# A change to a kernel

A Trainium2 kernel in Tile. Each change is traced through the code before it is run; then its result is given, and at the end why.

## The inputs

From the reference program:

~~~python
kernel_name = 'mk_xattn_ffn_d1_seqx_r4_3b9cda'
~~~

The reference program's inputs, by name, type and shape:

~~~text
x: float32 [8, 256, 512]
ctx_2048: float32 [8, 256, 512]
mask_Bx1x2048_fk1: float32 [8, 1, 512]
L0_xattn_Wq: float32 [256, 256]
L0_xattn_bq: float32 [256]
L0_xattn_Wk: float32 [256, 256]
L0_xattn_bk: float32 [256]
L0_xattn_Wv: float32 [256, 256]
L0_xattn_bv: float32 [256]
L0_ffn_router_w: float32 [8, 512]
L0_ffn_shared_gate: float32 [352, 512]
L0_ffn_shared_up: float32 [352, 512]
L0_ffn_shared_down: float32 [512, 352]
L0_ffn_w_gate: float32 [8, 352, 512]
L0_ffn_w_up: float32 [8, 352, 512]
L0_ffn_w_down: float32 [8, 512, 352]
~~~

## The kernel

This version passes the check below. Parts that the changes do not touch are left out, as marked.

~~~python
from collections import deque
from contextlib import ExitStack
import concourse.bass as bass
import concourse.tile as tile
from concourse import mybir
from concourse.masks import make_identity, make_upper_triangular
from concourse._compat import with_exitstack
F32 = mybir.dt.float32
BF16 = mybir.dt.bfloat16
I32 = mybir.dt.int32
AF = mybir.ActivationFunctionType
ALU = mybir.AluOpType
AX = mybir.AxisListType
PSUM = bass.MemoryType.PSUM
P = 128
B, C, T = 8, 256, 512
HEADS, HD = 16, 16
E, I = 8, 352
NKC = T // P
ICH = [(0, 128), (128, 128), (256, 96)]
ECH = [(0, 128), (128, 128), (I - 128, 128)]
BIG = 1.0e6
EPS = 1e-5
NG = 4
NSTEP = 4
NB = B - 1
NS = 2 * B
ROWS = NS * P
NOWHERE = 2 * ROWS
NT = 2 * NS + E - 1
SURE = 2 * 2 * NB - (E - 1)
SIZES = (SURE, NT - SURE)
# ... lines 33 to 38 stand in the diff
    ctx: ExitStack,
    tc: tile.TileContext,
    x: bass.AP,
    src: bass.AP,
    mask: bass.AP,
    Wq: bass.AP,
    bq: bass.AP,
    Wk: bass.AP,
    bk: bass.AP,
    Wv: bass.AP,
    bv: bass.AP,
    router_w: bass.AP,
    shared_gate: bass.AP,
    shared_up: bass.AP,
    shared_down: bass.AP,
    w_gate: bass.AP,
    w_up: bass.AP,
    w_down: bass.AP,
    out: bass.AP,
):
    nc = tc.nc
    ctx.enter_context(tc.manual_schedule())
    def pool(name, bufs, **kw):
        return ctx.enter_context(tc.tile_pool(name=name, bufs=bufs, **kw))
    const = pool("const", 1)
    wts = pool("wts", 1)
    one = pool("one", 1)
    two = pool("two", 2)
    three = pool("three", 3)
    four = pool("four", 4)
    five = pool("five", 5)
    six = pool("six", 6)
    ten = pool("ten", 10)
    dram = pool("dram", 1, space=bass.MemoryType.DRAM)
    ps_s = pool("ps_s", 1, space=PSUM)
    ps_av = pool("ps_av", 1, space=PSUM)
    ps_m = pool("ps_m", 2, space=PSUM)
    ring = deque([1, 2, 0])
    ENDING = [False]
    def bank(shape, dt, name, own=False):
        ring.rotate(-1)
        i = 0 if own else ring[-1]
        if i == 0:
            return ps_m.tile(shape, dt, tag="long", name=name, bufs=1)
        if i in (3, 4):
            return ps_s.tile(shape, dt, tag=f"s{i - 2}", name=name)
        if i == 5:
            return ps_av.tile(shape, dt, tag="av", name=name)
        return ps_m.tile(shape, dt, tag="mm", name=name)
    turn = [0]
    def evacuate(dst, ps):
        turn[0] ^= 1
        if turn[0]:
            nc.vector.tensor_copy(dst, ps)
        else:
            nc.scalar.copy(dst, ps)
    BESIDE = [False]
    def multiply(ps, weights, moving, **flags):
        m = weights.shape[-1]
        step = 32 if BESIDE[0] else P
        for j in range(0, m, step):
            cols = slice(j, min(j + step, m))
            nc.tensor.matmul(ps[cols], weights[:, cols], moving, **flags)
    S = {}
    def load_batch(b):
        mb = one.tile([P, T], F32, tag="mb", name=f"mb{b}")
        nc.sync.dma_start(out=mb, in_=mask[b, 0].partition_broadcast(P))
        ct = one.tile([P, 2, T], F32, tag="ctx", name=f"ctx{b}")
        nc.sync.dma_start(out=ct, in_=src[b].rearrange("(h p) t -> p h t", p=P))
        S[b].update({"mb": mb, "ctx": ct})
    def load_x(b):
        xt = three.tile([P, 2, T], F32, tag="x", name=f"x{b}")
        nc.sync.dma_start(out=xt, in_=x[b].rearrange("(h p) t -> p h t", p=P))
        S[b] = {"x": xt}
    def load_square(W, queue=nc.scalar):
        nat = five.tile([P, 2, C], F32, tag="acc", name="wnat")
        queue.dma_start(out=nat, in_=W.rearrange("(o p) c -> p o c", p=P))
        return nat
    S[0] = {
        "x": three.tile([P, 2, T], F32, tag="x", name="x0"),
# ... lines 119 to 148 left out
    identb = const.tile([P, P], BF16, name="identb")
    before = const.tile([P, P], BF16, name="before")
# ... lines 151 to 156 left out
    wrap = const.tile([P, B * E - 1], F32, name="wrap")
    pack = const.tile([P, PACK3 + PACK8], F32, name="pack")
    so_far = const.tile([P, B, E], F32, name="so_far")
    place0 = const.tile([P, 2, 2], F32, name="place0")
    twice = const.tile([P, P], BF16, name="twice")
    HZ = []
    for i in range(2):
        HZ.append(const.tile([P, I], BF16, name=f"hz{i}"))
    bvb = const.tile([P, C], F32, name="bvb")
    NM = []
    for i in range(2):
        nm = const.tile([P, 32], F32, name=f"nm{i}")
        NM.append(nm)
# ... lines 170 to 172 left out
    zs = dram.tile([2 * ROWS, T], BF16, name="zs")
    ACC = [[dram.tile([P, T], F32, name=f"accd{b}_{tt}") for tt in range(2)] for b in range(NB - 1)]
    scattered, FETCHED, LATE_ROWS, PICKED = {}, [], [], []
    def scatter(to, rows, what, **bounds):
        i = nc.gpsimd.indirect_dma_start(
            to[:, :], bass.IndirectOffsetOnAxis(ap=rows, axis=0), what, None, **bounds
        ).ins
        for j in FETCHED if to is xs else ():
            tc.declare_no_dep(i, j, reason="these tiles hold rows of other batches alone")
        if to is xs and FETCHED:
            LATE_ROWS.append(i)
        for j in PICKED if to is zs else ():
            tc.declare_no_dep(i, j, reason="tiles from here on hold no rows of these tokens")
        before = scattered.setdefault(to.name, [])
        for j in before:
            tc.declare_no_dep(i, j, reason="a row that is written twice gets the same values")
        before.append(i)
    terms = const.tile([P, 2, 2, NG // 2], F32, name="terms")
    def row_terms():
        nc.vector.memset(terms, 0.0)
        for a in range(2):
# ... lines 194 to 196 left out
            nc.vector.tensor_scalar(beta[:, 0, a : a + 1], R0, -BIG, None, ALU.mult)
            nc.vector.tensor_add(beta[:, 1, a : a + 1], R0, R1)
            for R, big in ((R1, -BIG), (R0, BIG)):
                nc.vector.scalar_tensor_tensor(
                    terms[:, 0, a], R.to_broadcast([P, 2]), big, terms[:, 0, a], ALU.mult, ALU.add
# ... lines 202 to 204 left out
    def bias_terms():
# ... lines 206 to 208 left out
        def spread_out():
            for side in range(2):
                for a in range(2):
                    nc.vector.scalar_tensor_tensor(
                        alpha[:, side, a], pt[:, side], mine[:, a : a + 1], terms[:, side, a], ALU.mult, ALU.add
# ... lines 214 to 234 left out
    def weight_thunks():
        def up_rows(W, dst, ic):
            i0, n = ICH[ic]
# ... lines 238 to 245 left out
        def down_rows(W, dst, hc):
            nat = five.tile([P, I], F32, tag="acc", name="wnat")
            nc.sync.dma_start(out=nat, in_=W[hc * P : (hc + 1) * P, :])
            def go():
                pt = ps_m.tile([P, 3, P], F32, tag="mm", name="pt")
                for ic, (i0, n) in enumerate(ICH):
                    nc.tensor.transpose(pt[:n, ic, :], nat[:, i0 : i0 + n], ident)
# ... lines 253 to 256 left out
        def of(gate, up, down, gu, d):
            for m, W in ((0, gate), (1, up)):
                for ic in range(3):
                    yield lambda W=W, m=m, ic=ic: up_rows(W, gu[:, m], ic)
            for hc in range(NKC):
                yield lambda hc=hc: down_rows(down, d, hc)
        todo = list(of(shared_gate, shared_up, shared_down, sguT, sdT))
        ahead = deque()
        def one_more():
            while todo and len(ahead) < 4:
                ahead.append(todo.pop(0)())
# ... lines 268 to 291 left out
    def normal(out, row, stats, engine):
        mv, rs = stats
        off = four.tile([P, 1], F32, tag="off", name="off")
        engine.tensor_scalar(off, mv[:, 0:1], rs, -1.0, ALU.mult, ALU.mult)
        engine.tensor_scalar(out, row, rs, off, ALU.mult, ALU.add)
    def mask_context(b, engine=nc.gpsimd):
# ... lines 298 to 310 left out
    def project_v(b, sc):
# ... lines 312 to 321 left out
        def rows():
            for a in range(2):
                nc.vector.scalar_tensor_tensor(
                    V[:, sc, :, :, 2 * a, :].rearrange("p c j d -> p (c j) d"),
                    by_side(bvb)[:, a], mcol[:, b * 4 + sc : b * 4 + sc + 1], by_side(ps)[:, a],
                    ALU.mult, ALU.add,
                )
        return product, rows
    def whole_v(b, sc):
        product, rows = project_v(b, sc)
        for kc in range(2):
            product(kc)
        rows()
    QK = {}
    EXTRA = {}
    def extra_rows(G, side, engine, which=(0, 1)):
        b, g = divmod(G, NG)
        if True:
            for a in which:
# ... lines 341 to 344 left out
                else:
                    engine.tensor_scalar(t, S[b]["mb"], at, be, ALU.mult, ALU.add)
                EXTRA[G + a, side] = t
    def project_qk(G, side):
# ... lines 349 to 356 left out
        def rows(a):
            t = four.tile([P, T], F32, tag="qk"[side], name=f"{'qk'[side]}{G + a}")
            nc.vector.scalar_tensor_tensor(
                t, ps, mine[:, a : a + 1], EXTRA.pop((G + a, side)), ALU.mult, ALU.add
            )
            QK.setdefault(G + a, [None, None])[side] = t
        return product, rows
    nm_first = three.tile([P, NSTEP, P], F32, tag="e", name="nm_first")
    def row_max(G, tci, half, tag="s1", later=False):
        q, k = QK[G]
        ps = ps_s.tile([P, 2, T], F32, tag=tag, name=tag)
        for jj in range(2):
            r = slice(32 * (2 * half + jj), 32 * (2 * half + jj) + 32)
            nc.tensor.matmul(ps[:, jj, :], q[r, tci * P : (tci + 1) * P], k[r, :], start=True, stop=True)
        if G:
            c0 = 8 * half + tci
            to = NM[G % 2][:, c0 : c0 + 5 : 4]
        else:
            c0 = 64 * half + HD + 2
# ... lines 376 to 400 left out
    def exp_scores(G, sc, half, tag="s2"):
# ... lines 402 to 405 left out
        for jj in range(2):
            r = slice(32 * (2 * half + jj), 32 * (2 * half + jj) + 32)
            nc.tensor.matmul(ps[:, jj, :], k[r, sc * P : (sc + 1) * P], q[r, :], start=True, stop=True)
        home = SPARE.get((G, sc, half))
# ... lines 410 to 417 left out
        ET[G, sc][half] = e
# ... lines 419 to 453 left out
    def residual(b, tt, engine=nc.gpsimd):
# ... lines 455 to 461 left out
    def token_norm(b, tt, engine=nc.gpsimd):
# ... lines 463 to 473 left out
    def turn_tokens(b, tt):
# ... lines 475 to 484 left out
        if b == B - 1:
            round_tokens(b, tt, nc.vector)
    def round_tokens(b, tt, engine=nc.gpsimd):
# ... lines 488 to 493 left out
    def route(b, tts=(0, 1), rows_first=False):
# ... lines 495 to 538 left out
        def left():
            nc.vector.scalar_tensor_tensor(sm("left"), t[0], -2.0, t["w"], ALU.mult, ALU.add)
# ... lines 541 to 544 left out
        def parts():
            t["part"] = part = one.tile([P, 2, n, E], F32, tag=f"r{n}_part", name="part")
            nc.vector.scalar_tensor_tensor(part, both, 0.5, of_choice(t["comb16"]), ALU.mult, ALU.mult)
# ... lines 548 to 567 left out
        def rows():
# ... lines 569 to 587 left out
        of = lambda f, i: lambda: f(i)
        pick = lambda i: [of(best, i), of(hit, i), of(ranked, i)]
        chain = [
            logits, largest, shift, total, share_of, weights, *pick(0),
            of(first, 0), of(only, 0), left, *pick(1), of(first, 1), of(only, 1),
        ]
        places = [count, counted, rows, place]
# ... lines 595 to 617 left out
    def expert_map(part):
        n = NB + part
# ... lines 620 to 624 left out
        def sm(nm, k=B):
# ... lines 626 to 629 left out
        def ceiling():
            nc.vector.tensor_scalar(sm("to", B + 1)[:, 1 : n + 1], t["c"][:, :n], P / 2 - 0.5, ROUND, ALU.add, ALU.add)
        def tiles():
            to = t["to"][:, 1 : n + 1]
            nc.vector.tensor_scalar(to, to, ROUND, 1.0 / P, ALU.subtract, ALU.mult)
        def floor():
            nc.vector.tensor_scalar(sm("f", 1)[:, 0], t["c"][:, n - 1], P / 2 - 0.5, ROUND, ALU.subtract, ALU.add)
        def whole():
            f = t["f"][:, 0]
            nc.vector.tensor_scalar(f, f, ROUND, 1.0 / P, ALU.subtract, ALU.mult)
# ... lines 640 to 644 left out
            nc.vector.tensor_copy(t["to"][:, 0], M["done"])
        def fresh():
            nc.vector.tensor_sub(sm("d")[:, :n], t["to"][:, 1 : n + 1], t["to"][:, :n])
        def upto_each():
            t["part"] = three.tile([P, B, E, E], F32, tag="extra", name="part")
# ... lines 650 to 659 left out
        def shifts():
            g = sm("c")[:, :n]
            nc.vector.scalar_tensor_tensor(g, every(base0), 1.0 / P, t["to"][:, 1 : n + 1], ALU.mult, ALU.add)
# ... lines 663 to 685 left out
        def packed():
            t["rhs"] = rhs = one.tile([P, PACK3 + PACK8], BF16, tag="m_rhs", name="rhs")
            nc.vector.tensor_scalar(rhs[:, :PACK3], pack[:, :PACK3], t["r"][:, :1], None, ALU.mult)
            nc.vector.tensor_scalar(rhs[:, PACK3:], pack[:, PACK3:], t["r"][:, 1:], None, ALU.mult)
# ... lines 690 to 697 left out
        def counted(x):
            nc.vector.tensor_scalar(x, x, float(SURE), None, ALU.min)
# ... lines 700 to 704 left out
        def covered():
# ... lines 706 to 710 left out
        first = [held, ceiling, tiles] + ([floor, whole, limited] if part == 0 else [begun, limited])
        if part == 0:
            split = [lambda: (not_taken(), taken(), covered(), done())]
# ... lines 714 to 720 left out
    def expert_tiles():
        XT, HT = {}, {}
        AHEAD = 3
        ROW, NAMED, EIGHT, WHO = ([], []), ([], []), ([], []), {}
        of_part = lambda t: (1, t - SURE) if t >= SURE else (0, t)
        def fetch(t):
# ... lines 727 to 733 left out
            loads = [nc.sync.dma_start_transpose(out=XT[t], in_=xs[bass.ds(row, P), :T]).ins]
            WHO[t] = ten.tile([P, 4], BF16, tag="who", name="who")
            queue = nc.sync
            if NAMED[part] and t % 2:
                queue, row = nc.scalar, row_in(NAMED[part], i)
            loads.append(queue.dma_start(out=WHO[t], in_=xs[bass.ds(row, P), T : T + 4]).ins)
            if part == 0:
                for i in loads:
                    for j in LATE_ROWS:
                        tc.declare_no_dep(i, j, reason="this tile holds rows of other batches alone")
# ... lines 744 to 754 left out
        def numbers(what, n, engine, top):
            why = "experts and rows are bounded where they are counted"
# ... lines 757 to 760 left out
            return v
        def experts(part):
            EIGHT[part].extend(numbers(M["e", part], (SIZES[part] + 7) // 8, mybir.EngineType.PE, 8**8 - 1))
        def weights_of(t, W, n, at):
            per, cols = W
            if (t, per) not in FIRST:
                find(t, per)
            return cols[:, bass.ds(FIRST[t, per] + at, n)]
        def find(t, per):
            part, i = of_part(t)
            v, i = EIGHT[part][i // 8], i % 8
            first = nc.tensor.to_reg(((v // 8**i) % 8 if i else v % 8) * per)
            FIRST[t, per] = nc.tensor.snap(
                first, min_val=0, max_val=(E - 1) * per, guaranteed_mod_val=0, out_of_modulus=per
            )
        def gate_up_of(t):
            xT = XT.pop(t)
            pg = bank([P, I], F32, "eg")
            pu = bank([P, I], F32, "eu")
            for m, ps in ((0, pg), (1, pu)):
                for kc in range(NKC):
                    if (m, kc) == (1, NKC - 1) and 0 < t:
                        find(t - 1, DN[0])
                    nc.tensor.matmul(
                        ps, xT[:, kc, :], weights_of(t, GU, I, (m * NKC + kc) * I),
                        start=(kc == 0), stop=(kc == NKC - 1),
                    )
            th = two.tile([P, I], F32, tag="th", name="eth")
            nc.scalar.activation(th, pg, AF.Tanh, scale=0.5)
            nc.vector.scalar_tensor_tensor(HZ[t % 2], th, 1.0, pu, ALU.add, ALU.mult)
            fetch(t + AHEAD)
        def turn_h(t):
            ps = bank([P, 3, P], BF16, "pht")
            for ic, (i0, n) in enumerate(ECH):
                nc.tensor.transpose(ps[:, ic, :], HZ[t % 2][:, i0 : i0 + n], identb)
            HT[t] = two.tile([P, 3, P], BF16, tag="hT", name="hT")
            evacuate(HT[t], ps)
        def down_of(t):
            ht = HT.pop(t)
            ps = bank([P, T], F32, "ey")
            for ic in range(3):
                nc.tensor.matmul(ps, ht[:, ic, :], weights_of(t, DN, T, ic * T), start=(ic == 0), stop=(ic == 2))
            who = WHO.pop(t)
            y = late("mb", 2)[:, t % 6, :] if t % 6 < 2 else late("xm")[:, t % 6 - 2, :]
            nc.scalar.activation(y, ps, AF.Copy, scale=who[:, 2:4].bitcast(F32))
            scatter(zs, who[:, :2].bitcast(I32), y, bounds_check=2 * ROWS - 1, oob_is_err=False)
        def stream(first, end):
            todo = []
            for t in range(first, end + 2):
                if t < end:
                    todo.append((1.3, lambda t=t: gate_up_of(t)))
                if first + 2 <= t:
                    todo.append((0.7, lambda t=t: down_of(t - 2)))
                if first + 1 <= t <= end:
                    todo.append((0.2, lambda t=t: turn_h(t - 1)))
            return todo
        return lambda: [fetch(t) for t in range(AHEAD)], named, experts, stream(0, NT)
    def give_back():
        halves = [(b, tt) for b in range(B) for tt in range(2)][:NS]
        room = deque(
            [four.tile([P, T], F32, tag=tag, name="again") for tag in "qk" for _ in range(3)]
        )
        for _ in range(3):
            e = three.tile([P, 2, T], F32, tag="e", name="again2")
            room.extend(e[:, i, :] for i in range(2))
        byrow = zs.rearrange("(r c) t -> r c t", c=2)
        Z = []
        def rooms(pool, tag, n, tiles=1):
            for _ in range(tiles):
                z = pool.tile([P, n, 2, T], BF16, tag=tag, name="z_" + tag)
                Z.extend(z[:, j] for j in range(n))
        def all_rooms():
            rooms(two, "V", 3, 2)
            rooms(three, "extra", 1, 3)
            rooms(two, "xT", 2)
            rooms(three, "x", 2, 2)
            rooms(five, "acc", 1)
        def again(b, tt):
            S[b]["acc", tt] = a = room.popleft()
            nc.gpsimd.dma_start(out=a, in_=ACC[b][tt])
# ... lines 841 to 847 stand in the diff
            for c in range(2):
                nc.vector.tensor_add(a, a, Z[n][:, c, :])
        def store(n, queue):
            b, tt = halves[n]
            queue.dma_start(out=out[b, tt * P : (tt + 1) * P, :], in_=S[b]["acc", tt])
        return (
            deque(lambda of=of: again(*of) for of in halves[: 2 * (NB - 1)]),
            results, add, store, lambda n, c: Z[n][:, c, :],
        )
    def shared_units(b, own):
        s, t = S[b], {}
        n = ICH[2][1]
        more = E if b < B - 1 else 0
        def product(ps, m, ic, more=0):
            i0, n = ICH[ic]
            return [
                lambda kc=kc: multiply(
                    ps, sguT[:, m, kc, i0 : i0 + n + more], s["xT"][:, kc, :], start=(kc == 0), stop=(kc == NKC - 1)
                )
                for kc in range(NKC)
            ]
        def gate():
            th = two.tile([P, 2, C], F32, tag="th", name="th")
            nc.scalar.activation(th, t[0], AF.Tanh, scale=0.5)
            t["th"] = th
        def first(ic=slice(0, 2)):
            nc.vector.scalar_tensor_tensor(t["h"][:, ic, :], t["th"][:, ic, :], 1.0, t[1][:, ic, :], ALU.add, ALU.mult)
        def rest(m):
            if m == 0:
                t["h"] = one.tile([P, 3, C], F32, tag="hs", name="h")
                t["gu"] = bank([P, 2, C], F32, "pgu", own)
                return product(t["gu"][:n, m, :], m, 2)
            return product(t["gu"][: n + more, m, :], m, 2, more)
        def last():
            th = two.tile([P, C], F32, tag="th", name="th")
            nc.scalar.activation(th[:n, :], t["gu"][:n, 0, :], AF.Tanh, scale=0.5)
            nc.vector.scalar_tensor_tensor(t["h"][:n, 2, :], th[:n, :], 1.0, t["gu"][:n, 1, :], ALU.add, ALU.mult)
            if more:
                s["logT"] = logT = one.tile([E, C], F32, tag="logT", name="logT")
                nc.scalar.copy(logT, t["gu"][n : n + E, 1, :])
        def part(m, ic):
            if ic == 0:
                t[m] = bank([P, 2, C], F32, "pg" if m == 0 else "pu", own)
            return product(t[m][:, ic, :], m, ic)
        def fine(begin, end=None):
            todo = []
            def go(kc):
                if kc == 0:
                    todo.extend(begin())
                todo[kc]()
                if kc == NKC - 1 and end:
                    end()
# ... lines 900 to 906 stand in the diff
                    t["y"] = bank([P, T], F32, "psy", b != NB - 1)
# ... lines 908 to 914 stand in the diff
                return
            halfway = own and tt == 1 and b < NB - 1
            if half == 1 and (ic == 2 or ic == 1 and halfway):
                acc = s["acc", tt]
                if halfway:
                    cols = slice((ic - 1) * T // 2, ic * T // 2)
                else:
                    cols = slice(0, T)
                nc.vector.scalar_tensor_tensor(acc[:, cols], t["y"][:, cols], 0.5, acc[:, cols], ALU.mult, ALU.add)
                if ic == 2 and b < NB - 1:
                    nc.sync.dma_start(out=ACC[b][tt], in_=acc)
            elif ic == 2 and half is None:
                acc = s["acc", tt]
                nc.vector.scalar_tensor_tensor(acc, t["y"], 0.5, acc, ALU.mult, ALU.add)
                if b < NB - 1:
                    nc.sync.dma_start(out=ACC[b][tt], in_=acc)
        def final(tt):
            acc, y = s["acc", tt], t["y", tt]
            for c in range(2):
                nc.tensor.matmul(y, twice, own_results(2 * b + tt, c), start=False, stop=(c == 1))
            for i, queue in enumerate((nc.sync, nc.scalar)):
                cols = slice(i * T // 2, (i + 1) * T // 2)
                nc.vector.scalar_tensor_tensor(acc[:, cols], y[:, cols], 0.5, acc[:, cols], ALU.mult, ALU.add)
                queue.dma_start(out=out[b, tt * P : (tt + 1) * P, cols], in_=acc[:, cols])
        units = (
            fine(lambda: rest(0)) + fine(lambda: rest(1), last)
            + fine(lambda: part(0, 0)) + fine(lambda: part(0, 1), gate)
            + fine(lambda: part(1, 0)) + fine(lambda: part(1, 1), (lambda: first(1)) if own else first)
            + (
# ... lines 944 to 950 stand in the diff
    last = B * NG
    LEAD = 2
    STEPS = 8 * NG
    SHARED = [
        (10, 1), (11, 3), *((n, 1) for n in range(12, 25)), (25, 2), (26, 1), *((n, 1) for n in range(29, 32)),
        *((STEPS + n, 1) for n in range(5)), (STEPS + 5, 2), (STEPS + 6, 1), (STEPS + 7, 3), (STEPS + 8, 1),
        (STEPS + 9, 1),
    ]
    SOONER = [(n, 1 + n % 2 * 2) for n in range(10, 22)]
    FIRST_ROWS = [
# ... lines 961 to 967 stand in the diff
        *((STEPS + n, 1) for n in range(12, 16)),
    ]
    def spread(plan, items, at):
        items = [go[1] if isinstance(go, tuple) else go for go in items]
        for n, count in at:
            while len(plan) <= n:
                plan.append([])
            for _ in range(count):
                plan[n].append(items.pop(0))
        assert not items
    def busy(n, into=None):
        for _ in range(n):
            nc.tensor.transpose(into or idle, ident, ident)
    idle = ps_av.tile([P, P], F32, tag="av", name="idle")
    def square(nat, dst, scale, *where):
        pt = turn_square(nat, *where).rearrange("p k (c o) -> p k c o", c=2)
        if scale == 1.0:
            nc.scalar.copy(dst, pt)
        else:
            nc.scalar.mul(dst, pt, scale)
    s0 = S[0]
    s0["xm"] = one.tile([P, 2, T], F32, tag="xm", name="xm0")
    def shifted(i):
        mv, rs = s0["stats", i]
        nc.vector.scalar_tensor_tensor(
            s0["xm"][:, i, :], s0["x"][:, i, :], mv[:, 0:1], s0["mb"], ALU.subtract, ALU.mult
        )
    def scaled(i):
        nc.scalar.mul(s0["xm"][:, i, :], s0["xm"][:, i, :], s0["stats", i][1])
    row_terms()
    busy(9)
    spread_out = bias_terms()
    ps = ps_m.tile([P, T], F32, tag="mm", name="psm")
    nc.tensor.matmul(ps, top, mrow, start=True, stop=True)
    nc.scalar.copy(s0["mb"], ps)
    start_stats(0, 0)
    spread_out()
    shifted(0)
    extra_rows(0, 0, nc.scalar, (0,))
    busy(2)
    square(wq_nat, WqT, 0.25, ps_s, "s2")
    start_stats(0, 1)
    scaled(0)
    shifted(1)
    busy(3)
    square(wk_nat, WkT, 1.0, ps_s, "s1")
    extra_rows(0, 1, nc.scalar, (0,))
    busy(6)
    nc.vector.tensor_scalar(s0["xm"][:, 1, :], s0["xm"][:, 1, :], s0["stats", 1][1], None, ALU.mult)
    mask_context(0, nc.vector)
    q_part, q_rows = project_qk(0, 0)
    k_part, k_rows = project_qk(0, 1)
    q_part(0)
    busy(2)
    q_part(1)
    q_rows(0)
    for kc in range(2):
        k_part(kc)
    k_rows(0)
    extra_rows(0, 0, nc.scalar, (1,))
    extra_rows(0, 1, nc.scalar, (1,))
    wv = turn_square(wv_nat, ps_s, "s2")
    busy(5)
    nc.scalar.copy(WvT, wv)
    q_rows(1)
    k_rows(1)
    for nm in (nm_first, *NM):
        nc.gpsimd.memset(nm, 0.0)
    for e in range(E):
        nc.gpsimd.memset(rank[:, e : e + 1], float(E - e))
    nc.gpsimd.tensor_copy(identb, ident)
    make_upper_triangular(nc, before, 1.0, diag=False)
    nc.gpsimd.memset(onesb, 1.0)
    nc.gpsimd.memset(upto, 0.0)
    for e in range(E):
        nc.gpsimd.memset(base0[:, e : e + 1], float(ROWS * e))
        nc.gpsimd.memset(upto[:, e, : e + 1], 1.0)
    for i in range(8):
        nc.gpsimd.memset(eights[:, i : i + 1], float(8**i))
    for i in range(3):
        nc.gpsimd.memset(thirds[:, i : i + 1], float(P**i))
    nc.gpsimd.iota(spot, [[SURE, 2]], channel_multiplier=1, allow_small_or_imprecise_dtypes=True)
# ... lines 1050 to 1052 left out
    mnat = five.tile([B * 4, P], F32, tag="acc", name="mnat")
    nc.sync.dma_start(out=mnat, in_=mask.rearrange("b o (c p) -> (b o c) p", p=P))
    mcol = const.tile([P, B * 4], F32, name="mcol")
    mturn = const.tile([P, B * BLOCKS], F32, name="mturn")
# ... lines 1057 to 1062 left out
    for r in range(8):
# ... lines 1064 to 1068 left out
        if r == 0:
            pt = ps_m.tile([P, B * 4], F32, tag="long", name="pt", bufs=1)
            nc.tensor.transpose(pt, mnat, ident[: B * 4, : B * 4])
# ... lines 1072 to 1094 left out
            in_=blank.rearrange("p (o t) -> p o t", o=1).to_broadcast([P, r1 - r0, WIDE]),
        )
    clears = [(1.0, lambda i=i: clear(i)) for i in range(E * PIECES)]
    FFN = {
        0: {4: residual, 6: token_stats, 7: token_norm, 9: turn_tokens, 14: round_tokens},
        2: {6: residual, 7: token_stats, 8: token_norm, 9: turn_tokens, 10: round_tokens},
    }
    LAST_FFN = {3: residual, 5: token_stats}
    LATER, NEWV = {}, {}
    SPARE.update({(last - 2, 3, 0): "x", (last - 1, 1, 0): "x", (last - 1, 3, 0): "V"})
    V_AT = {
        21: [(0, 0), (0, 1), (0, 2)], 23: [(1, 0), (1, 1)], 24: [(1, 2)],
        27: [(2, 0), (2, 1), (2, 2), (3, 0)], 28: [(3, 1), (3, 2)],
    }
    later = []
    extra_rows(2, 0, nc.gpsimd)
    project = {}
    def project_pair(G):
        at = 8 * (G - 2)
        sides = {}
        def put(n, go):
            project.setdefault(at + n, []).append(go)
        def part(n, side, kc):
            def go():
                if kc == 0:
                    sides[side] = project_qk(G, side)
                sides[side][0](kc)
            put(n, go)
        def rows(n, side, a):
            put(n, lambda: sides[side][1](a))
        extra = lambda n, side: put(n, lambda: extra_rows(G, side, nc.gpsimd))
        def whole(side, places):
            for kc, n in enumerate(places[:2]):
                part(n, side, kc)
            for a, n in enumerate(places[2:]):
                rows(n, side, a)
        if G == 2:
            whole(0, (1, 1, 1, 2))
            extra(1, 1)
            whole(1, (3, 3, 3, 4))
        elif G % 4 == 2:
            extra(-5, 0)
            whole(0, (-3, -1, -1, 0))
            extra(1, 1)
            whole(1, (1, 3, 3, 8))
        else:
            extra(-5, 1)
            whole(1, (-3, -1, -1, 0))
            extra(1, 0)
            whole(0, (1, 3, 3, 4))
    for G in range(2, last, 2):
        project_pair(G)
    for b in range(B):
        plan = later + [[] for _ in range(STEPS - len(later))]
        if b == 0:
            spread(plan, clears, [(n, 1) for n in range(8, 45) if n % 8 != 4])
            spread(plan, weights, [(11, 1), (13, 1), (15, 1), (27, 1), (29, 1), (31, 1)])
        if 1 <= b <= 4:
            for n in range(6):
                plan[5 * n + 1].append(casts.pop(0))
        if 2 <= b <= 5:
            for n in range(6):
                plan[(9, 12, 16, 20, 25, 28)[n]].append(turns.pop(0))
        if b == 1:
            plan[14].append(packing)
        if b == NB - 1:
            for n in range(4):
                plan[4 * n + 18].append(lambda n=n: nc.gpsimd.memset(dT[: 3 * P - I, 2 * n : 2 * n + 2, 2], 0.0))
        if 0 < b < B - 1:
            spread(plan, route(b - 1), ROUTE)
            units, early = shared_units(b - 1, True)
            spread(plan, units, SHARED)
            plan[28].append(early)
        elif b == B - 1:
            units, early = shared_units(b - 1, True)
            spread(plan, units[:24], SOONER)
            plan[20].append(early)
            units = units[24:]
            first_rows = route(b - 1, rows_first=True)
            row_map, numbers_of, covered = expert_map(0)
# ... lines 1175 to 1181 stand in the diff
            plan[29] += [lambda: divide(last - 2), lambda: experts(0)]
            plan[26] += [lambda: token_norm(b, 0, nc.vector)]
        later = plan[STEPS:]
        plan = plan[:STEPS]
        for g in range(NG):
            G = NG * b + g
            for h in range(8):
                st, half = divmod(h, 2)
                short = G == 0 and h < 6
                R = 8 * (G + 1) + h + LEAD - short
                if (G or h) and R // 8 < last:
                    row_max(R // 8, (R % 8) // 2, R % 2)
                largest = take_max(G + 1) if h == 7 - LEAD and G + 1 < last and not short else None
                final = R // 8 >= last
                if not final:
                    exp_scores(G, st, half if short else 1 - half)
                elif half == 0:
                    exp_scores(G, st, 1, "s1")
                    exp_scores(G, st, 0, "s2")
                if 0 < b and 8 * g + h == (17 if b < B - 1 else 15):
                    plan[8 * g + h].pop(0)()
                if G == 0 and h == 0:
                    row_max(1, 0, 1)
                BESIDE[0] = half == 0 and (st > 0 or G > 0)
                if half == 0 and st > 0:
                    attend(G, st - 1)
                if G > 0 and h == 0:
                    attend(G - 1, NSTEP - 1)
                if largest:
                    largest()
                if G > 0:
                    pb, pg = divmod(G - 1, NG)
                    if h == 1:
                        turn_sums(G - 1)
                    if h == 2 and G < last - 1:
                        divide(G - 1)
                    if b == pb == B - 1 and pg == 1:
                        if h in LAST_FFN:
                            LAST_FFN[h](pb, 0)
                    elif pg % 2 == 1 and h == 3:
                        for n, do in FFN[g].items():
                            LATER[8 * G + n] = (lambda do=do, pb=pb, tt=pg // 2: do(pb, tt)), do
                    if LATER.get(8 * G + h, (0, turn_tokens))[1] is not turn_tokens:
                        LATER.pop(8 * G + h)[0]()
                n = 8 * g + h
                if b + 2 < B:
                    if n == 24:
                        load_x(b + 2)
                    elif n == 30:
                        start_stats(b + 2, 1)
                if b + 1 < B:
                    if n == (4 if b else 8):
                        load_batch(b + 1)
                    elif n == 7 and b:
                        start_stats(b + 1, 0)
                    elif n == (8 if b else 10):
                        mask_context(b + 1)
                    elif n == 9 or n == 11:
                        start_norm(b + 1, n // 11)
                    elif n in V_AT:
                        for sc, kc in V_AT[n]:
                            if kc == 0:
                                NEWV[sc] = project_v(b + 1, sc)
                            if kc < 2:
                                NEWV[sc][0](kc)
                            else:
                                NEWV.pop(sc)[1]()
                if b == 0 and n == 2:
                    load_x(1)
                elif b == 0 and n in (7, 8):
                    start_stats(1, n - 7)
                if b == 0 and g == 0 and h in (0, 5, 7):
                    whole_v(0, (0, 5, 7).index(h) + 1)
                for go in project.pop(8 * G + h, ()):
                    go()
                for go in plan[8 * g + h]:
                    go()
                if 8 * G + h in LATER:
                    LATER.pop(8 * G + h)[0]()
                if G == 0 and h == 5:
                    row_max(1, 3, 1)
                    take_max(1)()
                    busy(3, ps_m.tile([P, P], F32, tag="long", name="idle", bufs=1))
    BESIDE[0] = False
    tiles, units = deque(tiles), deque(units)
    def some(todo, n):
        for _ in range(min(n, len(todo))):
            go = todo.popleft()
            (go[1] if isinstance(go, tuple) else go)()
    attend(last - 1, NSTEP - 1)
    turn_sums(last - 1)
    ring.extend([3, 4, 5])
    ENDING[0] = True
    some(units, 6)
    named(0)
    some(tiles, 1)
    divide(last - 1)
    some(tiles, 2)
    some(units, len(units))
    again, results, add, store, own_results = give_back()
    AT = {
        2: [lambda: turn_tokens(B - 1, 0), lambda: residual(B - 1, 1, nc.vector)],
        3: [lambda: token_stats(B - 1, 1)],
        4: [lambda: token_norm(B - 1, 1, nc.vector)],
# ... lines 1286 to 1298 stand in the diff
        some(tiles, 3)
        for go in AT.get(n, ()):
            go()
        some(short, PARTS.get(n, 0))
        if again and (n < 9 or n > 20 and n % 2 == 0):
            again.popleft()()
        if 33 <= n < 36:
            results(at_hand, nc.scalar)
            at_hand += 1
        elif n >= 36:
            for _ in range(3):
                results(at_hand, nc.sync)
                at_hand += 1
        if n >= 35:
            if n > 35:
                store(added - 1, nc.gpsimd)
            add(added)
            added += 1
# ... lines 1317 to 1323 stand in the diff
    some(fill, 2)
    some(tiles, 1)
    while at_hand < NS:
# ... lines 1327 to 1342 stand in the diff
    "L0_ffn_router_w", "L0_ffn_shared_gate", "L0_ffn_shared_up", "L0_ffn_shared_down",
    "L0_ffn_w_gate", "L0_ffn_w_up", "L0_ffn_w_down",
]
_OUTS = [((B, C, T), "float32")]
def kernel(**inputs):
    import numpy as _np
    import concourse.bacc as _bacc
    import concourse.tile as _tile
    from concourse import mybir as _mybir
    from concourse.bass_utils import run_bass_kernel_spmd as _run
    nc = _bacc.Bacc("TRN2", target_bir_lowering=False, num_devices=1)
    arrays, args = {}, []
    for name in _INS:
        a = _np.ascontiguousarray(inputs[name])
        arrays[f"in_{name}_dram"] = a
        args.append(nc.dram_tensor(f"in_{name}_dram", a.shape, _mybir.dt.from_np(a.dtype), kind="ExternalInput").ap())
    for i, (shape, dtype) in enumerate(_OUTS):
        dt = _mybir.dt.from_np(_np.dtype(dtype))
        args.append(nc.dram_tensor(f"out_{i}_dram", shape, dt, kind="ExternalOutput").ap())
    with _tile.TileContext(nc) as tc:
        xattn_ffn_kernel(tc, *args)
    r = _run(nc, [arrays], core_ids=[0])
    got = tuple(r.results[0][f"out_{i}_dram"] for i in range(len(_OUTS)))
    return got[0]
~~~

## The check

Each version is built for the chip and then run in the instruction-level simulator with its race detector on. The run must end, and the outputs must be finite and agree with the reference within bounds. A version can fail by a data race, a semaphore race, a deadlock, NaN or inf, wrong values, a read of memory that it has not written, or a refusal by the build. The simulator fills memory that was never written with NaN and refuses most reads of bytes that still belong to an earlier tile. Tile gives a tile its slot at its first write; tiles of one tag take their slots in the order in which the code first writes them, while other ready work may be reordered; a deadlock over slots is found when the kernel is built. The race detector takes semaphore waits and drains, with what follows from them, as order. Queue order serves between TensorE's matmuls and transposes, except in the row-tile case below; on another engine it does not order a compute instruction's write after an earlier compute instruction's read, whatever the distance. It also counts as data races, when nothing orders them, two engines on one PSUM bank and 32-partition quadrant, reads included; two matmuls from different row tiles of one tiling mode into one bank and quadrant; and two Pool instructions in which different Q7 cores both read or both write the same 16 partitions, the cores being counted from each operand's start partition. A wait on an engine's compute instruction covers its earlier compute instructions. Most reads of SBUF or PSUM bytes last written under another tensor's name are refused, padding included.

## Change 1, to the kernel above

~~~diff
--- before.py
+++ after.py
@@ -33,6 +33,7 @@
 STARTS = (0, SURE)
 PACK3, PACK8 = (max(SIZES) + 2) // 3, (max(SIZES) + 7) // 8
 ROUND = 1.5 * 2**23 * P
+SETTLED = [SURE + max(E, 2 * (2 * b + 2) - SURE + E - 1) for b in range(B)]
 WIDE = T + 32
 @with_exitstack
 def xattn_ffn_kernel(
@@ -841,7 +842,16 @@
         def results(n, queue):
             if not Z:
                 all_rooms()
-            PICKED.append(queue.dma_start(out=Z[n], in_=byrow[n * P : (n + 1) * P]).ins)
+            assert len(scattered[zs.name]) >= SETTLED[n // 2]
+            load = queue.dma_start(out=Z[n], in_=byrow[n * P : (n + 1) * P]).ins
+            for j in scattered[zs.name][SETTLED[n // 2] :]:
+                tc.declare_no_dep(load, j, reason="these tiles hold no rows of these tokens")
+            for j in scattered[zs.name][SETTLED[n // 2] - 8 : SETTLED[n // 2]]:
+                tc.add_manual_dep(
+                    load, j.name, mybir.DependencyInfo(mybir.DependencyClass.Sync, mybir.DependencyReason.DATA),
+                    reason="these tiles may hold rows of these tokens",
+                )
+            PICKED.append(load)
         def add(n):
             b, tt = halves[n]
             a = S[b]["acc", tt]
@@ -900,7 +910,7 @@
             return [(0.43, lambda kc=kc: go(kc)) for kc in range(NKC)]
         def down(tt, ic, half=None):
             i0, n = ICH[ic]
-            if ic == 0 and not half:
+            if not half and ic == (0 if own else 2):
                 if (b, tt) == (B - 1, 1):
                     t["y"] = ps_av.tile([P, T], F32, tag="av", name="psy")
                 else:
@@ -908,7 +918,7 @@
             cols = slice(None) if half is None else slice(half * T // 2, (half + 1) * T // 2)
             multiply(
                 t["y"][:, cols], t["h"][:n, ic, tt * P : (tt + 1) * P], sdT[:n, ic, cols],
-                start=(ic == 0), stop=(ic == 2 and b < B - 1),
+                start=(ic == (0 if own else 2)), stop=(ic == 2 and own),
             )
             if b == B - 1:
                 t["y", tt] = t["y"]
@@ -944,7 +954,7 @@
                 [(0.43, lambda tt=tt, ic=ic, half=half: down(tt, ic, half))
                  for tt in range(2) for half in range(2) for ic in range(3)]
                 if own else
-                [(0.86, lambda tt=tt, ic=ic: down(tt, ic)) for tt in range(2) for ic in range(3)]
+                [(0.86, lambda tt=tt, ic=ic: down(tt, ic)) for tt in range(2) for ic in (2, 0, 1)]
             )
         )
         return (units, lambda: first(0)) if own else (units, final)
@@ -961,7 +971,7 @@
         (15, 2), (16, 2), (17, 1), (18, 2), (19, 2), (20, 2), (21, 3), (22, 4), (23, 12),
     ]
     ROW_MAP = [(24, 11), (25, 10)]
-    FETCH_AT = 26
+    FETCH_AT = 28
     ROUTE = [
         (17, 1), (18, 1), (19, 1), (20, 2), (21, 1), (22, 2), (24, 2), (25, 2), (26, 1), (27, 2), (28, 1),
         (29, 3), (31, 1), (STEPS + 1, 1), (STEPS + 9, 1), (STEPS + 10, 1), (STEPS + 11, 2),
@@ -1175,7 +1185,7 @@
             fetch, named, experts, tiles = expert_tiles()
             spread(plan, first_rows, FIRST_ROWS)
             spread(plan, row_map, ROW_MAP)
-            plan[FETCH_AT] += numbers_of + [fetch] + covered
+            plan[FETCH_AT] += numbers_of + [fetch]
             plan[22] += [lambda: ring.remove(0)]
             plan[22] += [go for _, go in units[:2]]
             units = units[2:]
@@ -1286,13 +1296,14 @@
         5: [lambda: turn_tokens(B - 1, 1)],
         19: [lambda: named(1)],
         20: [lambda: experts(1)],
+        24: [lambda: nc.gpsimd.tensor_scalar(twice, identb, 2.0, None, ALU.mult)],
     }
     rows = route(B - 1, rows_first=True)
     row_map, numbers_of, _ = expert_map(1)
     short = deque(
-        rows[:-3] + row_map[:4] + rows[-3:-2] + row_map[4:9] + rows[-2:-1] + row_map[9:14] + rows[-1:] + row_map[14:] + numbers_of
+        covered + rows[:-3] + row_map[:4] + rows[-3:-2] + row_map[4:9] + rows[-2:-1] + row_map[9:14] + rows[-1:] + row_map[14:] + numbers_of
     )
-    PARTS = {6: 1, 7: 6, 8: 6, 9: 5, 10: 5, 11: 4, 12: 5, 13: 6, 14: 7, 15: 3, 16: 2, 17: 2}
+    PARTS = {6: 2, 7: 6, 8: 6, 9: 5, 10: 5, 11: 4, 12: 5, 13: 6, 14: 7, 15: 3, 16: 2, 17: 2}
     at_hand, added = 0, 0
     n = 2
     while len(tiles) > 3:
@@ -1317,7 +1328,6 @@
         n += 1
     assert not short and not again
     more, final = shared_units(B - 1, False)
-    nc.gpsimd.tensor_scalar(twice, identb, 2.0, None, ALU.mult)
     fill = deque(more)
     some(fill, 2)
     some(tiles, 2)
@@ -1327,16 +1337,25 @@
         results(at_hand, nc.sync)
         at_hand += 1
     store(added - 1, nc.gpsimd)
-    some(fill, 20)
-    while added < 2 * NB:
+    def add_next():
+        nonlocal added
         add(added)
-        store(added, nc.gpsimd if added % 2 else nc.sync)
+        store(added, nc.gpsimd if added < 10 else nc.sync)
         added += 1
+    for n in range(20):
+        some(fill, 1)
+        if n in (0, 2, 6, 9, 12, 15):
+            add_next()
     ring.remove(5)
-    some(fill, 3)
+    for n in range(3):
+        some(fill, 1)
+        add_next()
     final(0)
-    some(fill, 3)
+    some(fill, 1)
+    add_next()
+    some(fill, 2)
     final(1)
+    assert added == 2 * NB and not fill
 _INS = [
     "x", "ctx_2048", "mask_Bx1x2048_fk1",
     "L0_xattn_Wq", "L0_xattn_bq", "L0_xattn_Wk", "L0_xattn_bk", "L0_xattn_Wv", "L0_xattn_bv",
~~~

### Trace

1. The hunks, in order.
- `SETTLED` is a new Python list, one count of `zs` scatters per batch.
- `results`: a load of `zs` drops its edges to scatters from `SETTLED` on and gains `Sync` edges to the eight before it.
- `down`: for `own=False` the order becomes ic 2, 0, 1. The `start` and `stop` flags and the first allocation of `t["y"]` follow it.
- `FETCH_AT` goes from 26 to 28. `covered` moves from that step to the head of `short`, and `PARTS[6]` goes from 1 to 2.
- `twice` is written at n=24 instead of after the loop.
- In the tail, adds and stores are interleaved with `fill`, and the store queues change.

2. Values of `SETTLED`. SURE = 2·2·7−7 = 21, SIZES = (21, 18), NT = 39. The entry is 21+max(8, 4b−10): 29 for b=0 to 4, 31 for b=5, 35 for b=6, 39 for b=7. `max`, `E`, `SURE` and `B` are all defined above it.

3. The assertion in `results`. `stream` has 117 items and three run before the loop, so trip n runs gate n, down n−2 and turn n−1, and n−1 scatters exist after it. The loop covers n=2 to 38.
- n=33: load 0 with 32 scatters, needs 29.
- n=36: loads 3, 4, 5 with 35, need 29.
- n=38: loads 9, 10, 11 with 37, need 29 and 31.
- After the last tiles: loads 12 to 15 with 39, need 35 and 39.

Every assertion holds.

4. Could a tile at or past `SETTLED[b]` hold rows of batch b? `ceiling` and `tiles` give, per batch and expert, the count of tiles begun, and `fresh` takes differences by batch. This reads as an order by the batch that begins a tile. Rows up to batch b number 4b+4 tiles' worth, so at most 4b+4+7 tiles are begun.

Part 0 takes 21 tiles of those full after seven batches (`floor`, `whole`, `limited`). If all 21 are begun by batch b, at most 4b+11−21 = 4b−10 remain. Otherwise only unfilled last tiles remain, at most one per expert, so 8. The maximum of the two is exactly the formula. The ordering lines themselves are partly left out. The kernel's own `PICKED` exemption, under which scatters from 32 on hold no rows of batch 0, agrees with that order.

5. Is a scatter below `SETTLED−8` still ordered before the load? Its automatic edge is not removed, since only the slice from `SETTLED` on is exempted. If the tracker kept only recent writers, a second route exists. `y` is `late("mb", 2)[:, t % 6, :]` or `late("xm")[:, t % 6 - 2, :]`, six places, so the activation of t+6 waits for scatter t to finish reading and completing. For SETTLED=29 the manual edges cover scatters 21 to 28. Scatter 20 is finished before the activation of tile 26, whose scatter is waited on. Scatters 15 to 20 are all reached this way, and older ones step back by six. Issue order on the Pool queue is not needed. The Trainium skill's DMA page says that placing two DMAs on one queue does not order a read after an earlier DMA's write, and that the completion semaphore does; here there is one.

6. The manual edge's form: `tc.add_manual_dep(load, j.name, ...)`, with `load` and `j` both `.ins`, the same kind as passed to `declare_no_dep`. The two slices are disjoint, so no edge is both added and exempted. Scatters precede the load, so no cycle arises. Scatters after a load are exempted through `PICKED`, and each has an index of at least the `SETTLED` value by the assertion.

7. `down` for b=7. Units: six `fine` groups of 4 make 24, then six downs. For tt=0: ic=2 allocates `t["y"]` and has `start=True`, K=96; ic=0 and ic=1 have `start=False`. `stop=(ic == 2 and own)` is False, and `final` closes with `stop=(c == 1)`. Is `h[:96, 2]` ready? `last` runs at the end of the second group, before any down. `BESIDE[0]` is False, so each product is one matmul of 128 columns, and the start clears the whole bank on all four quadrants before the rest accumulate, as the PSUM page says of `first_mm`.

For `own=True`: start at ic 0, stop at ic 2, allocation at ic 0 with half 0 or None, as before; the old `b < B - 1` equals `own` here.

8. `FETCH_AT = 28`. The row map runs at steps 24 and 25, `numbers_of` then `fetch` at 28, `experts(0)` at 29, `named(0)` after the loop. `M["e", 0]` is therefore still produced before its register reads. Scatters of the first rows are placed by step 23, so `LATE_ROWS` still holds only later ones. The tag of `XT` is left out, so its slot order against steps 26 to 28 is not traced.

9. `covered` at n=6. Is its length one? Old `PARTS` sums to 52 and the new to 53, and `split` is a one-element list, which fits. Its readers are part 1's `begun` and `limited`, in `row_map` behind the first 27 entries of `rows`; `covered` stands at the head of `short`, so the values are written first. Its inputs come from `expert_map(0)`; the next users of those tags, `expert_map(1)`, are first written after it. Tiles written between step 28 and n=6 include the `again` tiles on tags q and k; no printed line makes `split` read those. Its body is left out.

10. `twice` at n=24: the Pool engine reads `identb` and writes a `const` tile in SBUF, both bf16, legal there. Its only printed reader is the matmul in `final`, far later. No earlier reader exists, so there is no write after read.

11. Tail counts. n=35 to 38 add 0 to 3, so `added` is 4, and `store(3)` follows. Fill: 2+2 before, 26 left. The loop takes 20 and performs 6 adds (4 to 9); three more units with adds 10, 11, 12; `final(0)`; one unit and add 13; two units; `final(1)`. That is 14 = 2·NB and 26 units, so the closing assertion holds. `nonlocal added` binds the kernel's local. `ring.remove(5)` still falls after unit 24 and before the first down.

12. Could the interleaved adds deadlock? `add(4)` on VectorE waits for load 4, which waits for scatters below 29. All 39 tiles and all 16 loads are issued before the first `add_next`, and none waits on `fill` of later code. Each store follows its own add. `Z[14]` and `Z[15]` are loaded before `final` reads them.

13. Weighing: the riskiest new access is the `zs` load that no longer waits for the latest scatters. The ceiling count of step 4 and the six places of `y` in step 5 close it. Left-out bodies (`split`, the tag of `XT`) leave some slot risk. A pass is forecast.

Verdict before the run: it passes the check (chance of passing: 77 in 100).

### Result

The version passed the check.

## Why change 1 passed

A near version failed with a data race:

~~~text
RaceCondition: Single-core race (core 0)
READ(zs_153) without proper synchronization with prior op WRITE(zs_153) that updates DMASW2_49 to 208, but this READ only waited on DMASW2_49 >= 192. Both are SDMA packets (numbered per (queue, engine) ring, over the whole run, in the order their producers registered them): prior is packet #98 on SWDGE queue 0 (qPoolDynamic) engine 0; current is packets on HWDGE queue of SP (qSPDynamicHW) engines 0,1,2,3,4,5,6,7,8,9,10,11,12,13,14,15 (#309 on engine 0): different DMA queues, and nothing but a waited semaphore orders packets across queues. Remedy: wait the earlier DMA's semaphore before issuing [cut]
[cut]
~~~

From that version to this one:

~~~diff
--- before.py
+++ after.py
@@ -847,4 +847,9 @@
             for j in scattered[zs.name][SETTLED[n // 2] :]:
                 tc.declare_no_dep(load, j, reason="these tiles hold no rows of these tokens")
+            for j in scattered[zs.name][SETTLED[n // 2] - 8 : SETTLED[n // 2]]:
+                tc.add_manual_dep(
+                    load, j.name, mybir.DependencyInfo(mybir.DependencyClass.Sync, mybir.DependencyReason.DATA),
+                    reason="these tiles may hold rows of these tokens",
+                )
             PICKED.append(load)
         def add(n):
@@ -967,5 +972,5 @@
     ]
     ROW_MAP = [(24, 11), (25, 10)]
-    FETCH_AT = 26
+    FETCH_AT = 28
     ROUTE = [
         (17, 1), (18, 1), (19, 1), (20, 2), (21, 1), (22, 2), (24, 2), (25, 2), (26, 1), (27, 2), (28, 1),
@@ -1181,5 +1186,5 @@
             spread(plan, first_rows, FIRST_ROWS)
             spread(plan, row_map, ROW_MAP)
-            plan[FETCH_AT] += numbers_of + [fetch] + covered
+            plan[FETCH_AT] += numbers_of + [fetch]
             plan[22] += [lambda: ring.remove(0)]
             plan[22] += [go for _, go in units[:2]]
@@ -1297,7 +1302,7 @@
     row_map, numbers_of, _ = expert_map(1)
     short = deque(
-        rows[:-3] + row_map[:4] + rows[-3:-2] + row_map[4:9] + rows[-2:-1] + row_map[9:14] + rows[-1:] + row_map[14:] + numbers_of
+        covered + rows[:-3] + row_map[:4] + rows[-3:-2] + row_map[4:9] + rows[-2:-1] + row_map[9:14] + rows[-1:] + row_map[14:] + numbers_of
     )
-    PARTS = {6: 1, 7: 6, 8: 6, 9: 5, 10: 5, 11: 4, 12: 5, 13: 6, 14: 7, 15: 3, 16: 2, 17: 2}
+    PARTS = {6: 2, 7: 6, 8: 6, 9: 5, 10: 5, 11: 4, 12: 5, 13: 6, 14: 7, 15: 3, 16: 2, 17: 2}
     at_hand, added = 0, 0
     n = 2
~~~

The easiest place to break is a load of `zs` in `results`. `declare_no_dep(load, j, ...)` frees it from every scatter at or after `SETTLED[n // 2]`, so the scatters just below that count must still be waited for. The lines that hold it add a `Sync` edge to each of `scattered[zs.name][SETTLED[n // 2] - 8 : SETTLED[n // 2]]`.

The near version keeps the exemption and lacks these edges. Its message shows an SP read of `zs` that waited for `DMASW2_49 >= 192` while a `qPoolDynamic` write takes it to 208: one completion of 16 short, the twelfth increment instead of the thirteenth. The message names no scatter; likely it is one below the count that holds rows of those tokens. The edges that were left automatically evidently did not cover it; why is not printed.

Older scatters follow from `y`. Its six places (`t % 6`) make tile t+6's activation wait for scatter t, and eight edges span more than six.

The rule, from the message and the Trainium skill's DMA page: nothing but a waited semaphore orders packets across queues. The other differing hunks, `FETCH_AT` and the move of `covered`, do not touch `zs` loads.

The trace in hindsight. The forecast was right. Step 5 decided it, through the manual edges and the six places of `y`.

Step 5 is likely false in "Its automatic edge is not removed": the near version has the same exempted slice, yet its read waited for 192 where 208 was needed, so the automatic edges did not suffice. The step's second route, for SETTLED=29 edges to 21 to 28 and then 15 to 20 through `y`, recounts correctly and carries the case.

The counts in steps 2, 3, 9 and 11 recount: 29, 31, 35, 39; 32 scatters at n=33; 52 and 53; 26 units and 14 adds.

Steps 4, 8 and 9 rested partly on left-out lines. The pass settles, for these inputs in the simulator, the tile order and the late `covered`, and for the build the slots around step 28; a chip was not run.

To carry over. When a change exempts a DMA load from the later writers of a DRAM tensor, check that the last writers still needed are covered by semaphore waits, and that older ones are waited for too or follow from those waits, as here through a printed buffer reuse.
